# A change to a kernel

A Trainium2 kernel in raw Bass. Each change is traced through the code before it is run; then its result is given, and at the end why.

## The inputs

From the reference program:

~~~python
kernel_name = 'mk_sandwich_d1_jaxref_r4_1c79d3'
~~~

The reference program's inputs, by name, type and shape:

~~~text
L0_attn_hidden_states: float32 [4, 1024, 256]
L0_attn_Wq: float32 [256, 256]
L0_attn_Wk: float32 [256, 256]
L0_attn_fc1_w: float32 [16, 1]
L0_attn_fc1_b: float32 [16]
L0_attn_fc2_w: float32 [256, 16]
L0_attn_fc2_b: float32 [256]
L0_ffn_gate_w: float32 [256, 8]
L0_ffn_gate_b: float32 [8]
L0_ffn_w1: float32 [8, 256, 1024]
L0_ffn_b1: float32 [8, 1024]
L0_ffn_w2: float32 [8, 1024, 256]
L0_ffn_b2: float32 [8, 256]
~~~

## The kernel

This version passes the check below. Parts that the changes do not touch are left out, as marked.

~~~python
from contextlib import ExitStack
import numpy as np
import concourse.bass as bass
from concourse import mybir
F32 = mybir.dt.float32
F32R = mybir.dt.float32r
BF16 = mybir.dt.bfloat16
I32 = mybir.dt.int32
U32 = mybir.dt.uint32
ALU = mybir.AluOpType
ACT = mybir.ActivationFunctionType
AX_X = mybir.AxisListType.X
P = 128
# ... lines 14 to 16 left out
B, L, D = 4, 1024, 256
NT = B * L
KC = D // P
TB = L // P
TT = NT // P
INNER = 16
HK = INNER + 1
HID = 64
NE, F = 8, 1024
FC = F // P
TM = 256
TPE = NT // TM
MAXG = 2 * NT // TM + NE
AHEAD = 2
SG = 4
EARLY = 2
SPLITS = 4
WQ = FC * D // SPLITS
STEPS = TT // SG
REGION = NT + TM
XW = D + 4
ONE = 1
C_END, C_TILES, C_ROW = 0, NE, 2 * NE
TAB = MAXG + 2 * TPE + 1
C_ALL = C_ROW + TAB
# ... lines 42 to 48 stand in the diff
HID_LINKS = 3
MID_LINKS = RSQRT_LINKS + 1 + 1 + RSQRT_LINKS
FIRST = 6
ROUTE_LINKS = 11
def hold(eng, sem, value, passed):
    eng.wait_ge(sem, value)
    eng.sem_inc(passed, 1)
# ... lines 56 to 66 left out
def rsqrt(ch, out, var, work):
    dve = ch.eng
    v, y, t = work
    ch(dve.tensor_scalar(v, var, EPS, None, ALU.add))
    ch(dve.tensor_scalar(y.bitcast(I32), v.bitcast(I32), -0.5, RSQRT_MAGIC, ALU.mult, ALU.add))
    ch(dve.tensor_tensor(t, y, y, ALU.mult))
    ch(dve.tensor_tensor(t, t, v, ALU.mult))
    ch(dve.tensor_scalar(out, t, 0.375, -1.25, ALU.mult, ALU.add))
    ch(dve.tensor_tensor(t, t, out, ALU.mult))
    ch(dve.scalar_tensor_tensor(out=y, in0=t, scalar=1.875, in1=y, op0=ALU.add, op1=ALU.mult))
    ch(dve.tensor_tensor(t, y, y, ALU.mult))
    ch(dve.scalar_tensor_tensor(out=t, in0=t, scalar=-0.5, in1=v, op0=ALU.mult, op1=ALU.mult))
    ch(dve.scalar_tensor_tensor(out=out, in0=t, scalar=1.5, in1=y, op0=ALU.add, op1=ALU.mult))
def build(nc, x_in, wqT, wkT, fc1_w, fc1_b, fc2_wT, fc2_b, low_rows, gate_w, gate_b, w1, b1T, w2, b2,
# ... lines 81 to 84 left out
    sum_y = nc.dram_tensor("sum_y", [NT + TM, D], F32).ap()
    with ExitStack() as ctx:
# ... lines 87 to 91 left out
        ident = sb("ident", [P, P], F32)
# ... lines 93 to 99 left out
        w_hi0 = sb("w_hi0", [P, 2, FC * D], F32R)
        w_lo0 = sb("w_lo0", [P, 2, FC * D], F32R)
# ... lines 102 to 104 left out
        xt = sb("xt", [P, TM // P, XW], F32)
        xrow = sb("xrow", [P, TB, XW], F32)
# ... lines 107 to 110 left out
        tile_in = sem("tile_in")
        b1_taken = sem("b1_taken")
        passed = sem("passed")
        def load_weights(sp, e, par):
            sp.dma_start(w_stage[par][:, 0, :].rearrange("p (k f) -> p k f", k=KC),
                         w1[bass.ds(e, 1), :, :].rearrange("e (k p) f -> p (e k) f", p=P)).then_inc(weights_in[par], 16)
            sp.dma_start(w_stage[par][:, 1, :].rearrange("p (c d) -> p c d", c=FC),
                         w2[bass.ds(e, 1), :, :].rearrange("e (c p) d -> p (e c) d", p=P)).then_inc(weights_in[par], 16)
        def send_rows(pool, which):
            for i in which:
                pool.indirect_dma_start(
                    out=sorted_x, out_offset=bass.IndirectOffsetOnAxis(ap=slot_i[:, i:i + 1], axis=0),
                    in_=xrow[:, i % TB, :], in_offset=None).then_inc(rows_sent, 16)
        def high_piece(act, e, par, i, q):
            act.activation(w_hi[par][:, i, q * WQ:(q + 1) * WQ], w_stage[par][:, i, q * WQ:(q + 1) * WQ],
                           ACT.Copy).then_inc(w_hi_ready[i], 1)
# ... lines 127 to 133 left out
        def take_b1(act, place, e, par):
            if type(place) is not int or place > 0:
                act.wait_ge(b1_taken, place)
            act.activation(b1_now[par][:], b1_all[:, bass.ds(e, 1), :].rearrange("p e c -> p (e c)"),
                           ACT.Copy).then_inc(b1_taken, 1)
        block = ctx.enter_context(nc.Block())
        with ExitStack() as actx:
# ... lines 141 to 168 left out
            gatew = sa("gatew", [P, KC, NE], F32)
# ... lines 170 to 190 left out
            x3T = sa("x3T", [P, KC, L], F32)
# ... lines 192 to 218 left out
            pT = pa("pT", [P, 2, 512], F32)
            pP = pa("pP", [P, 2, 512], F32)
            pS = pa("pS", [P, 4, 512], F32)
            pA = pS[:, :, :].rearrange("p b (u d) -> p (b u) d", d=D)
            pLogT = pP[0:NE]
            pLog = pT[:, 0, 0:TB * NE]
            pWord = pP[0:1, 0, 0:P]
            pRank = pP[:, 1, 0:TB * NE]
            pTot = pP[:, 1, TB * NE:2 * TB * NE]
        with ExitStack() as ectx:
            def se(name, shape, dt):
                return sb(name, shape, dt, ectx)
            def pe_sum(name, shape, dt):
                return ectx.enter_context(nc.psum_tensor(name, shape, dt))
            xeT_hi = se("xeT_hi", [P, KC, TM], F32R)
            xeT_lo = se("xeT_lo", [P, KC, TM], F32R)
            h = se("h", [P, FC, TM], F32)
            h_hi = se("h_hi", [P, FC, TM], F32R)
            h_lo = se("h_lo", [P, FC, TM], F32R)
            y = se("y", [P, TM // P, D], F32)
            tag = se("tag", [P, TM // P, 4], F32)
            warm = se("warm", [P, NE], F32)
            wa = se("wa", [P, TM // P], F32)
            wb = se("wb", [P, TM // P], F32)
# ... lines 243 to 251 stand in the diff
        w_hi, w_lo = (w_hi0, w_hi1), (w_lo0, w_lo1)
        x_first = [sem("x_first0"), sem("x_first1")]
        x_second = sem("x_second")
# ... lines 255 to 258 left out
        b2_in = sem("b2_in")
# ... lines 260 to 270 left out
        qk_ready = sem("qk_ready")
# ... lines 272 to 286 left out
        x3_ready = sem("x3_ready")
        x3_turned = sem("x3_turned")
        x3T_ready = sem("x3T_ready")
        logitsT_done = sem("logitsT_done")
# ... lines 291 to 297 left out
        ranks_read = sem("ranks_read")
        rows_ready = sem("rows_ready")
# ... lines 300 to 307 left out
        tile_turned = sem("tile_turned")
        tag_saved = sem("tag_saved")
        xeT_hi_ready = sem("xeT_hi_ready")
        xeT_ready = sem("xeT_ready")
        l1_done = sem("l1_done")
        h_ready = sem("h_ready")
        h_hi_ready = sem("h_hi_ready")
        h_split = sem("h_split")
        l2_done = sem("l2_done")
        tag_link = sem("tag_link")
        y_added = sem("y_added")
        y_ready = sem("y_ready")
        y_meant = sem("y_meant")
        y_sent = sem("y_sent")
        y_left = sem("y_left")
        busy_link = sem("busy_link")
        busiest_known = sem("busiest_known")
# ... lines 325 to 334 stand in the diff
            for e in experts:
                end = eng.value_load(steer[0:1, C_END + e:C_END + e + 1], min_val=e * REGION,
                                     max_val=e * REGION + NT)
                eng.dma_start(sorted_x[bass.ds(end, TM), :].rearrange("(p a) c -> p a c", p=P),
                              fill[:]).then_inc(ends_filled, 16)
        @block.sync
        def _(sp):
# ... lines 342 to 345 left out
            sp.dma_start(ident[:], ident_c).then_inc(ident_in, 16)
# ... lines 347 to 350 left out
            for dst, src in ((fc1w[:], fc1_w.rearrange("i o -> o i").to_broadcast([P, INNER])),
                             (fc1b[:], fc1_b.rearrange("(o i) -> o i", o=1).to_broadcast([P, INNER])),
                             (gatew[:], gate_w.rearrange("(k p) e -> p k e", p=P)),
# ... lines 354 to 363 left out
            for b in range(2, B):
                sp.dma_start(x_all[:, b * TB:(b + 1) * TB, :],
                             x_rows[b * L:(b + 1) * L, :].rearrange("(t p) d -> p t d", p=P)).then_inc(x_rest, 16)
            sp.dma_start(b2_all[:].rearrange("p e d -> p (e d)"),
                         b2.rearrange("e d -> (e d)").rearrange("(o n) -> o n", o=1).to_broadcast([P, NE * D])
                         ).then_inc(b2_in, 16)
            sp.wait_ge(pool_set, 8)
            sp.dma_start(sum_y.rearrange("(t p) d -> p t d", p=P),
# ... lines 372 to 374 left out
            sp.wait_ge(busiest_known, 1)
            e0 = busiest(sp)
            load_weights(sp, e0, 0)
            load_weights(sp, (e0 + 1) & (NE - 1), 1)
            sp.wait_ge(rows_sent, AHEAD * BATCH_SENT)
            for g in range(AHEAD):
                if g > 0:
                    sp.wait_ge(tile_turned, g)
                    sp.wait_ge(tag_saved, g)
                sp.dma_start(xt[:], sorted_x[bass.ds(e0 * REGION + g * TM, TM), :].rearrange("(a p) c -> p a c", p=P)
# ... lines 385 to 402 stand in the diff
            pool.memset(ones[:], 1.0).then_inc(pool_set, 1)
            pool.memset(hid[:], 0.0).then_inc(pool_set, 1)
            pool.memset(fill[:], 0.0).then_inc(pool_set, 1)
# ... lines 406 to 411 left out
            with pool.Fori(0, B - 1) as b:
                hold(pool, rows_ready, b + 1, passed)
                send_rows(pool, range(2 * TB))
# ... lines 415 to 425 stand in the diff
            def norm_x(b):
                act.wait_ge(xn_stats, b + 1)
                act.wait_ge(xn_turned, b * 4)
# ... lines 429 to 431 left out
            def turn_hi(b):
                act.wait_ge(projected, b * 8)
                for n in range(2 * KC):
                    h, k = n // KC, n % KC
                    act.wait_ge(xn_turned, b * 4 + n + 1)
                    act.activation(xT_hi[:, k, h * 512:(h + 1) * 512], pT[:, n % 2, :],
                                   ACT.Copy).then_inc(xT_hi_ready, 1)
            def take_qk(b, roped_before, split_from=8):
                act.wait_ge(roped, 2 * roped_before)
                for n in range(8):
                    h, i, m = n // 4, (n // 2) % 2, n % 2
                    act.wait_ge(projected, b * 8 + n + 1)
                    act.activation(qk[:, i, m, h * 512:(h + 1) * 512], pP[:, n % 2, :],
                                   ACT.Copy).then_inc(qk_ready, 1)
# ... lines 446 to 450 left out
            def sum_exps(b, tiles):
                act.wait_ge(hid_ready, b + ONE)
                for t in tiles:
# ... lines 454 to 456 left out
                    act.activation(probs[:, 0:n],
                                   pS[:, 2 * (t % 2):2 * (t % 2) + 2, :].rearrange("p b n -> p (b n)")[:, 0:n],
                                   ACT.Exp, scale=1.0 / D ** 0.5,
                                   accum_out=osum[:, t:t + 1]).then_inc(summed, 1)
            def take_hid(c):
                act.wait_ge(hid_turned, c + 1 + ONE)
                act.activation(hidT[:].rearrange("p g n -> p (g n)"), pT[:, 0, :],
# ... lines 464 to 470 stand in the diff
                for bk in range(4):
# ... lines 472 to 494 stand in the diff
                    act.activation(logitsT[:, h, :], pLogT[:, h, :], ACT.Identity,
                                   bias=gateb[:, 0:1]).then_inc(logitsT_ready, 1)
            def weigh(c):
# ... lines 498 to 512 left out
                sum_exps(j + 1, range(FIRST, TB))
            with act.Fori(0, B - 2) as j:
                batch(j)
# ... lines 516 to 528 stand in the diff
            inner_ahead(1)
        @block.tensor
        def _(pe):
            pe.sem_inc(hid_turned, ONE)
            pe.sem_inc(l2_done, ONE)
            def turn_x(b):
                for n in range(2 * KC):
                    h, k = n // KC, n % KC
                    if n >= 2:
                        pe.wait_ge(xT_ready, b * 4 + n - 1)
                    for u in range(4):
# ... lines 540 to 542 left out
                        mm = pe.transpose(pT[:, n % 2, u * P:(u + 1) * P], xn[:, t, k * P:(k + 1) * P], ident[:])
                    mm.then_inc(xn_turned, 1)
            def project(b, routed):
                pe.wait_ge(ranks_read, routed + ONE)
                for n in range(8):
                    h, i, m = n // 4, (n // 2) % 2, n % 2
                    pe.wait_ge(xT_ready, b * 4 + 2 * (h + 1))
                    if n >= 2:
                        pe.wait_ge(qk_ready, b * 8 + n - 1)
                    tok = slice(h * 512, (h + 1) * 512)
                    mo = slice(m * P, (m + 1) * P)
                    for k in range(KC):
                        for w, x in ((wqk_lo, xT_hi), (wqk_hi, xT_hi), (wqk_hi, xT_lo)):
                            mm = pe.matmul(pP[:, n % 2, :], w[:, k, i, mo], x[:, k, tok],
                                           start=(k == 0 and w is wqk_lo), stop=(k == KC - 1 and x is xT_lo))
                    mm.then_inc(projected, 1)
            def score(b, tiles):
                pe.wait_ge(attn_added, b * TB)
                for t in tiles:
# ... lines 562 to 566 left out
                    for a in range(0, keys, 512):
                        n = min(512, keys - a)
                        bank = pS[:, 2 * (t % 2) + a // 512, :]
                        last = a + n == keys
                        for m in range(KC):
                            mm = pe.matmul(bank[:, 0:n], qkr[:, 0, m, t * P:(t + 1) * P],
                                           qkr[:, 1, m, a:a + n], start=(m == 0), stop=(m == KC - 1 and not last))
                        if last:
                            mm = pe.matmul(bank[:, n - P:n], identb[:], mask[:], start=False, stop=True)
                    mm.then_inc(scored, 1)
            def attention_mlp(c):
                pe.wait_ge(hid_ready, c + 1 + ONE)
                for g in range(TB // 2):
                    mm = pe.transpose(pT[:, 0, g * P:(g + 1) * P],
                                      hid[:, 2 * g:2 * g + 2, :].rearrange("p t h -> p (t h)"), ident[:])
                mm.then_inc(hid_turned, 1)
                pe.wait_ge(hidT_ready, c + 1)
                pe.wait_ge(summed, (c + 1) * TB)
                for g in range(TB // 2):
                    for j in range(2):
                        rows = slice(HID * j, HID * j + 3 * HK)
                        mm = pe.matmul(pA[:, 4 * j + g, :], hidT[rows, g, :], fc2_parts[rows, :],
                                       start=True, stop=True)
                    if g % 2 == 1:
                        mm.then_inc(mlp_done, 1)
            def turn_ahead(g):
# ... lines 593 to 648 stand in the diff
                    mm = pe.transpose(pLog[:, t * NE:(t + 1) * NE], logitsT[:, t // 4, t % 4 * P:(t % 4 + 1) * P],
                                      ident[0:NE, 0:NE])
                mm.then_inc(logits_done, 1)
# ... lines 652 to 665 left out
            with pe.Fori(0, B - 1) as j:
                attention_mlp(j)
                turn_x(j + 1)
                project(j + 1, j)
                gate(j, j + 2)
# ... lines 671 to 688 stand in the diff
            dve.sem_inc(ranks_read, ONE)
            dve.sem_inc(h_split, ONE)
            dve.sem_inc(y_added, ONE)
# ... lines 692 to 696 left out
            def scale_x(b):
                hold(dve, x_measured, b + 1, passed)
# ... lines 699 to 707 left out
            def turn_lo(b, pieces=range(2 * KC)):
                for n in pieces:
                    h, k = n // KC, n % KC
                    dve.wait_ge(xT_hi_ready, b * 4 + n + 1)
                    tok = slice(h * 512, (h + 1) * 512)
                    dve.tensor_tensor(xT_lo[:, k, tok], pT[:, n % 2, :], xT_hi[:, k, tok].bitcast(F32),
                                      ALU.subtract).then_inc(xT_ready, 1)
            def rope(call, b, taken, n0, n1):
                dve.wait_ge(qk_ready, taken)
# ... lines 717 to 729 left out
            def hidden(c):
# ... lines 731 to 736 left out
                ch(dve.tensor_tensor(hid16[:], hid16[:],
                                     fc1b[:].rearrange("p (o i) -> p o i", o=1).to_broadcast([P, TB, INNER]),
                                     ALU.add))
# ... lines 740 to 742 left out
                dve.scalar_tensor_tensor(out=lo, in0=hid16[:], scalar=0.0, in1=hi.bitcast(F32),
                                         op0=ALU.max, op1=ALU.subtract).then_inc(hid_ready, 1)
# ... lines 745 to 753 left out
                for t in range(TB):
                    s = dve.bn_aggr(mmv[:, t, :], mstats[:, t, :])
                return s
# ... lines 757 to 767 stand in the diff
                dve.tensor_copy(h_hi[:, cs, :], h[:, cs, :]).then_inc(h_hi_ready, 1)
                dve.wait_ge(h_hi_ready, 4 * g + bk + 1)
# ... lines 770 to 790 stand in the diff
                dve.wait_ge(y_added, 2 * g + i + 1 + ONE)
# ... lines 792 to 798 stand in the diff
                dve.wait_ge(busy_link, 1)
                dve.max(most[:], held[:]).then_inc(busy_link, 1)
                dve.wait_ge(busy_link, 2)
                dve.max_index(busy_i[:], most[:], held[:]).then_inc(busiest_known, 1)
            def mid(c, ahead=False):
# ... lines 804 to 807 left out
                for t in range(TB):
                    xt = x_all[:, c * TB + t, :]
                    s = dve.scalar_tensor_tensor(out=xt, in0=pA[:, 4 * (t % 2) + t // 2, :],
                                                 scalar=mrstd[:, 0, t:t + 1], in1=xt,
                                                 op0=ALU.mult, op1=ALU.add).then_inc(attn_added, 1)
                hold(dve, attn_added, (c + 1) * TB, passed)
                for t in range(TB):
# ... lines 815 to 821 stand in the diff
                dve.scalar_tensor_tensor(out=mshift[:], in0=mmv[:, :, 0], scalar=-1.0, in1=mrstd[:, 1, :],
                                         op0=ALU.mult, op1=ALU.mult).then_inc(x3_stats, 1)
                ch.end()
            def route(c):
                ch = Chain(dve, route_link, c, ROUTE_LINKS, passed)
                hold(dve, logits_done, c + 1, passed)
# ... lines 828 to 834 left out
                dve.tensor_tensor(gdiff[:], top8[:, :, 1], top8[:, :, 0], ALU.subtract).then_inc(gdiff_ready, 1)
# ... lines 836 to 842 left out
                dve.tensor_tensor(chosen[:], onehot[:, 0], onehot[:, 1], ALU.add).then_inc(chosen_ready, 1)
                dve.wait_ge(rows_left, c + ONE)
                dve.wait_ge(x3_ready, (c + 1) * TB)
                dve.tensor_copy(xrow[:, :, D], ids[:, bass.ds(c * TB, TB)])
                dve.tensor_copy(xrow[:, :, D + 1], idxf[:, 0, :])
# ... lines 848 to 852 left out
                dve.tensor_tensor(pos[:], pRank.rearrange("p (t e) -> p t e", e=NE),
                                  carry[:, :, 0:TB].rearrange("p e t -> p t e"), ALU.add).then_inc(ranks_read, 1)
                dve.tensor_copy(scan_in[:, :, 0:1], carry[:, :, TB:TB + 1])
                dve.wait_ge(ranks_read, c + 1 + ONE)
# ... lines 857 to 864 left out
                dve.tensor_tensor(xrow[:, :, D + 3], gexp[:], xrow[:, :, D + 2],
                                  ALU.mult).then_inc(rows_ready, 1)
                ch.end()
            def first_rows(e0):
# ... lines 869 to 871 left out
                dve.tensor_scalar(row0[:, 0:1], row0[:, 0:1], float(AHEAD * TM), None, ALU.add).then_inc(row0_link, 1)
            def steer_table(e0):
                n = [0]
                def ch(ins):
                    n[0] += 1
                    ins.then_inc(steer_link, 1)
                    dve.wait_ge(steer_link, n[0])
# ... lines 879 to 894 left out
                dve.scalar_tensor_tensor(out=steer[:, C_TILES:C_TILES + NE], in0=base[0:1, :], scalar=32.0,
                                         in1=tiles[0:1, :], op0=ALU.mult, op1=ALU.add).then_inc(steer_ready, 1)
# ... lines 897 to 909 left out
                dve.scalar_tensor_tensor(out=gword[:], in0=gcol[:, 2:3], scalar=gcol[:, 3:4],
                                         in1=gcol[:, 1:2], op0=ALU.mult, op1=ALU.add).then_inc(words_ready, 1)
# ... lines 912 to 920 left out
            dve.tensor_tensor(wqk_lo[:], wqk, wqk_hi[:].bitcast(F32), ALU.subtract).then_inc(set_up, 1)
# ... lines 922 to 936 left out
            dve.tensor_copy(identb[:], ident[:]).then_inc(set_up, 1)
# ... lines 938 to 943 left out
            for j in range(2):
                rows = slice(HID * j, HID * j + 3 * HK)
                dve.bn_stats(fc2_stats[rows, :], fc2[rows, :]).then_inc(fc2_link, 1)
                dve.wait_ge(fc2_link, 3 * j + 1)
                dve.bn_aggr(fc2_mv[rows, :], fc2_stats[rows, :]).then_inc(fc2_link, 1)
                dve.wait_ge(fc2_link, 3 * j + 2)
                dve.tensor_scalar(fc2c[rows, :], fc2[rows, :], fc2_mv[rows, 0:1], None,
                                  ALU.subtract).then_inc(fc2_link, 1)
                dve.wait_ge(fc2_link, 3 * j + 3)
                dve.tensor_copy(fc2_hi[rows, :], fc2c[rows, :]).then_inc(set_up, 1)
            dve.wait_ge(set_up, 6)
            for j in range(2):
                rows = slice(HID * j, HID * j + 3 * HK)
                dve.scalar_tensor_tensor(out=fc2_parts[rows, :], in0=fc2_hi[rows, :].bitcast(F32),
                                         scalar=lowrow[rows, 0:1], in1=fc2c[rows, :],
                                         op0=ALU.mult, op1=ALU.add).then_inc(set_up, 1)
            rope(1, 0, 8, L // 2, L)
            dve.wait_ge(x_rest, 16 * (B - 2))
# ... lines 962 to 966 left out
            def batch(j, more):
# ... lines 968 to 973 left out
                turn_lo(j + 1, range(0, 2))
                aggregate_attn(j)
                turn_lo(j + 1, range(2, 4))
# ... lines 977 to 980 left out
                else:
                    split_ahead(range(5))
                route(j)
# ... lines 984 to 1012 stand in the diff
        y_tiles = sum_y[0:NT, :].rearrange("(p t) d -> p t d", p=P)
        def load_sums(sp, s):
            sp.dma_start(y_sum[s], y_tiles[:, s * SG:(s + 1) * SG, :]).then_inc(sum_in[s], 16)
        def is_last(e):
            return type(e) is int and e == NE - 1
        def over_tiles(eng, e0, start, first, none, tile):
            def expert(pair, par):
                e = pair * 2 + par
                both = eng.value_load(steer[0:1, bass.ds(C_TILES + e, 1)], min_val=0, max_val=(MAXG + AHEAD) * 32 + TPE)
                n, base = both & 31, both >> 5
                who = (e0 + e) & (NE - 1) if e0 is not None else None
# ... lines 1024 to 1043 left out
        def _(sp):
# ... lines 1045 to 1047 left out
            def load_tile(sp, word):
                hold(sp, rows_sent, (word & 1) * BATCH_SENT + (B - 1) * BATCH_SENT, passed)
                hold(sp, ends_filled, (word & 1) * END_SENT + ONE, passed)
                sp.dma_start(xt[:], sorted_x[bass.ds(word >> 1, TM), :].rearrange("(a p) c -> p a c", p=P)
                             ).then_inc(tile_in, 16)
# ... lines 1053 to 1057 left out
            def tile(e, who, par, g):
                word = tile_word(sp, g + 2 - AHEAD)
                hold(sp, tile_turned, g + 2, passed)
                hold(sp, tag_saved, g + 2, passed)
                load_tile(sp, word)
            e0 = busiest(sp)
            sp.wait_ge(steer_ready, 2)
            word = tile_word(sp, 0)
            sp.wait_ge(tile_turned, AHEAD)
            sp.wait_ge(tag_saved, AHEAD)
# ... lines 1068 to 1070 left out
            sp.wait_ge(tile_turned, AHEAD + 1)
            sp.wait_ge(tag_saved, AHEAD + 1)
            load_tile(sp, word)
            both = sp.value_load(steer[0:1, C_TILES + NE - 1:C_TILES + NE], min_val=0, max_val=(MAXG + AHEAD) * 32 + TPE)
# ... lines 1075 to 1077 left out
            sp.wait_ge(y_left, (both >> 5) + (both & 31) + ONE)
            hold(sp, tile_in, ((both >> 5) + (both & 31)) * 16 + 32, passed)
            for i in range(2):
                sp.wait_ge(w_split[i], NE)
            for s in range(EARLY):
                load_sums(sp, s)
        @block.gpsimd
        def _(pool):
            pool.wait_ge(steer_ready, 2)
# ... lines 1087 to 1093 stand in the diff
            over_tiles(pool, None, None, first, None, tile)
        @block.scalar
        def _(act):
            def turn_hi(g):
                act.wait_ge(tile_turned, g + 1)
                act.activation(xeT_hi[:], pX[:], ACT.Copy).then_inc(xeT_hi_ready, 1)
            def take_bank(par, g, bk):
                act.wait_ge(l1_done, 4 * g + bk + 1)
                for i in range(2):
                    c = 2 * bk + i
                    a = act.activation(h[:, c, :], pL[:, bk, i * TM:(i + 1) * TM], ACT.Gelu,
                                       bias=b1_now[par][:, c:c + 1])
                a.then_inc(h_ready, 1)
            def tile(e, who, par, g):
                act.wait_ge(b1_taken, e + 1)
                act.wait_ge(h_split, 4 * g + ONE)
# ... lines 1110 to 1112 left out
            def first(e, who, pair, par, g):
                act.activation(warm[:, bass.ds(e, 1)], iota_e[:, 0:1], ACT.Gelu)
# ... lines 1115 to 1119 left out
                act.wait_ge(h_split, 4 * g + ONE)
# ... lines 1121 to 1125 left out
                if not is_last(e):
                    act.wait_ge(l2_done, 2 * g + ONE)
                    for q in range(SPLITS):
                        high_piece(act, e + 1, 1 - par, 1, q)
                    take_b1(act, e + 1, (e0 + e + 1) & (NE - 1), 1 - par)
            def none(e, who, pair, par, base):
                if not is_last(e):
                    act.wait_ge(weights_in[1 - par], (pair + par + 1) * 32)
                    act.wait_ge(l2_done, 2 * base + ONE)
# ... lines 1135 to 1137 left out
                    take_b1(act, e + 1, (e0 + e + 1) & (NE - 1), 1 - par)
            e0 = busiest(act)
            act.wait_ge(steer_ready, 2)
            turn_hi(AHEAD)
# ... lines 1142 to 1153 stand in the diff
                hi, lo = w_hi[par], w_lo[par]
                pe.wait_ge(xeT_ready, g + 1)
                for bk in range(4):
                    for i in range(2):
                        c = 2 * bk + i
                        for k in range(KC):
                            col = slice(k * F + c * P, k * F + (c + 1) * P)
                            for w, x in ((lo, xeT_hi), (hi, xeT_hi), (hi, xeT_lo)):
# ... lines 1162 to 1168 stand in the diff
                    if c % 2 == 0:
                        pe.wait_ge(h_split, 4 * g + c // 2 + 1 + ONE)
                    for i in range(TM // P):
                        rows = slice(i * P, (i + 1) * P)
                        for s, w in ((h_lo, hi), (h_hi, hi), (h_hi, lo)):
                            mm = pe.matmul(pY[:, i, 0:D], s[:, c, rows], w[:, 1, c * D:(c + 1) * D],
                                           start=(c == 0 and s is h_lo), stop=(c == FC - 1 and w is lo))
                        if c == FC - 1:
                            mm.then_inc(l2_done, 1)
# ... lines 1178 to 1192 stand in the diff
                dve.tensor_copy(h_hi[:, cs, :], h[:, cs, :]).then_inc(h_hi_ready, 1)
                dve.wait_ge(h_hi_ready, 4 * g + bk + 1)
                dve.tensor_tensor(h_lo[:, cs, :], h[:, cs, :], h_hi[:, cs, :].bitcast(F32),
                                  ALU.subtract).then_inc(h_split, 1)
            def weigh_rows(who, g):
                dve.wait_ge(y_left, g + ONE)
                dve.wait_ge(tag_saved, g + 1)
                ch = Chain(dve, tag_link, g, TAG_LINKS)
                me = iota_e[:, bass.ds(who, 1)]
                dve.tensor_copy(dest[:], tag[:, :, 0])
                dve.scalar_tensor_tensor(out=wa[:], in0=tag[:, :, 1], scalar=me, in1=tag[:, :, 2],
                                         op0=ALU.is_equal, op1=ALU.mult)
                ch(dve.scalar_tensor_tensor(out=wb[:], in0=tag[:, :, 1], scalar=me, in1=tag[:, :, 3],
                                            op0=ALU.not_equal, op1=ALU.mult))
                ch(dve.tensor_tensor(weight[:], wa[:], wb[:], ALU.add))
                ch.end()
            def take_rows(who, g, i):
                dve.wait_ge(l2_done, 2 * g + i + 1 + ONE)
                dve.scalar_tensor_tensor(out=y[:, i, :], in0=pY[:, i, 0:D], scalar=1.0,
                                         in1=b2_all[:, bass.ds(who, 1), :].rearrange("p e d -> p (e d)"),
                                         op0=ALU.mult, op1=ALU.add,
                                         accum_out=y_mean[:, i:i + 1]).then_inc(y_added, 1)
                dve.wait_ge(y_added, 2 * g + i + 1 + ONE)
                dve.tensor_scalar(y_mean[:, i:i + 1], y_mean[:, i:i + 1], 1.0 / D, None,
                                  ALU.mult).then_inc(y_meant, 1)
                dve.wait_ge(y_meant, 2 * g + i + 1)
                dve.tensor_scalar(y[:, i, :], y[:, i, :], y_mean[:, i:i + 1], weight[:, i:i + 1],
                                  ALU.subtract, ALU.mult).then_inc(y_ready, 1)
            def tile(e, who, par, g):
                dve.wait_ge(l2_done, 2 * g + ONE)
                for bk in range(4):
                    split_bank(g, bk)
                weigh_rows(who, g)
                turn_lo(g + 1)
                for i in range(TM // P):
                    take_rows(who, g, i)
            def first(e, who, pair, par, g):
                dve.wait_ge(l2_done, 2 * g + ONE)
# ... lines 1231 to 1234 left out
                for bk in range(4):
                    split_bank(g, bk)
# ... lines 1237 to 1239 left out
                turn_lo(g + 1)
# ... lines 1241 to 1247 left out
            def none(e, who, pair, par, base):
                if not is_last(e):
                    dve.wait_ge(weights_in[1 - par], (pair + par + 1) * 32)
                    for i in range(2):
                        for q in range(SPLITS):
# ... lines 1253 to 1259 stand in the diff
                return sb(name, shape, dt, octx)
            def sm(name):
                return sem(name, octx)
            z = [so(f"z{s}", [P, SG, D], F32) for s in range(STEPS)]
# ... lines 1264 to 1277 left out
            def _(sp):
                for s in range(EARLY, STEPS):
# ... lines 1280 to 1324 left out
def constants():
    inv = np.float32(32.0) ** (-np.arange(0, D, 2, dtype=np.float32) / np.float32(D))
    ang = np.arange(L, dtype=np.float32)[None, :] * inv.astype(np.float32)[:, None]
    row, col = np.arange(P)[:, None], np.arange(P)[None, :]
# ... lines 1329 to 1363 left out
~~~

## The check

Each version is built for the chip and then run in the instruction-level simulator with its race detector on. The run must end, and the outputs must be finite and agree with the reference within bounds. A version can fail by a data race, a semaphore race, a deadlock, NaN or inf, wrong values, a read of memory that it has not written, or a refusal by the build. The simulator fills memory that was never written with NaN and refuses most reads of bytes that still belong to an earlier tile.

## Change 1, to the kernel above

~~~diff
--- before.py
+++ after.py
@@ -42,7 +42,7 @@
 BATCH_SENT = 2 * TB * 16
 SP_ENDS = 4
 END_SENT = NE * 16
-SEND_FIRST = 9
+SEND_FIRST = (6, 8, 11)
 RSQRT_LINKS = 10
 LN1_LINKS = 1 + RSQRT_LINKS
 ROPE_LINKS = 3
@@ -243,9 +243,13 @@
             weight = se("weight", [P, TM // P], F32)
             dest = se("dest", [P, TM // P], I32)
             y_mean = se("y_mean", [P, TM // P], F32)
-            se("pad_weights1", [P, 2 * D - 56], F32)
+            weight_ahead = se("weight_ahead", [P, TM // P], F32)
+            dest_ahead = se("dest_ahead", [P, TM // P], I32)
+            se("pad_weights1", [P, 2 * D - 60], F32)
             w_hi1 = se("w_hi1", [P, 2, FC * D], F32R)
             w_lo1 = se("w_lo1", [P, 2, FC * D], F32R)
+            se("pad_rows_ahead", [P, 2 * D + 16], F32)
+            y_ahead = se("y_ahead", [P, TM // P, D], F32)
             pL = pe_sum("pL", [P, 4, 512], F32)
             pX = pe_sum("pX", [P, KC, TM], F32)
             pY = pe_sum("pY", [P, 2, 512], F32)
@@ -325,10 +329,25 @@
         row0_link = sem("row0_link")
         CONSTS = 6 + 12
         TAG_LINKS = 2
-        pXa = pS[:, 0, :].rearrange("p (k n) -> p k n", k=KC)
-        pYa = pS[:, 1:3, :]
-        def l1_bank(bk):
-            return pS[:, 3 if bk % 2 == 0 else 0, :]
+        pXa = [pT[:, i, :].rearrange("p (k n) -> p k n", k=KC) for i in (1, 0)]
+        pYa = [pT[:, 1, :].rearrange("p (i d) -> p i d", d=D), pS[:, 1:3, 0:D]]
+        weights_ahead = [weight_ahead, weight]
+        dests_ahead = [dest_ahead, dest]
+        ys_ahead = [y_ahead, y]
+        def l1_bank(g, bk):
+            return pP[:, 1 - bk % 2, :] if g == 0 else pS[:, bk, :]
+        def turn_rows(pe, g):
+            pe.wait_ge(tile_in, 16 * (g + 1))
+            for k in range(KC):
+                for i in range(TM // P):
+                    mm = pe.transpose(pX[:, k, i * P:(i + 1) * P], xt[:, i, k * P:(k + 1) * P], ident[:])
+            mm.then_inc(tile_turned, 1)
+        def lower_rows(dve, g, turned):
+            dve.wait_ge(xeT_hi_ready, g + 1)
+            dve.tensor_tensor(xeT_lo[:], turned, xeT_hi[:].bitcast(F32), ALU.subtract).then_inc(xeT_ready, 1)
+        def save_tag(dve, g):
+            dve.wait_ge(tile_in, 16 * (g + 1))
+            dve.tensor_copy(tag[:], xt[:, :, D:XW]).then_inc(tag_saved, 1)
         def busiest(eng):
             return eng.value_load(busy_i[0:1, 0:1].bitcast(I32), min_val=0, max_val=NE - 1)
         def fill_ends(eng, experts):
@@ -385,18 +404,17 @@
                              ).then_inc(tile_in, 16)
             sp.wait_ge(ends_ready, 1)
             fill_ends(sp, range(SP_ENDS))
-        def scatter_rows(pool, i):
+        def scatter_rows(pool, i, rows, to):
             pool.indirect_dma_start(
-                out=sum_y, out_offset=bass.IndirectOffsetOnAxis(ap=dest[:, i:i + 1], axis=0),
-                in_=y[:, i, :], in_offset=None,
+                out=sum_y, out_offset=bass.IndirectOffsetOnAxis(ap=to[:, i:i + 1], axis=0),
+                in_=rows[:, i, :], in_offset=None,
                 compute_op=ALU.add).then_inc(y_sent, 16)
         @block.gpsimd
         def _(pool):
             def scatter_ahead(pool, g):
                 for i in range(TM // P):
                     pool.wait_ge(y_ready, 2 * g + i + 1)
-                    scatter_rows(pool, i)
-                hold(pool, y_sent, (g + 1) * 32, y_left)
+                    scatter_rows(pool, i, ys_ahead[g], dests_ahead[g])
             pool.sem_inc(rows_left, ONE)
             for dst, src in ((cos_sb, cos_t), (sin_sb, sin_t), (mask, mask_c), (tri, tri_c)):
                 pool.dma_start(dst[:], src).then_inc(tables_in, 16)
@@ -415,11 +433,15 @@
                 hold(pool, rows_sent, (b + 1) * BATCH_SENT, rows_left)
             pool.sem_inc(y_left, ONE)
             pool.wait_ge(sums_cleared, 16)
+            pool.wait_ge(rows_ready, B)
+            send_rows(pool, range(SEND_FIRST[0]))
             scatter_ahead(pool, 0)
-            pool.wait_ge(rows_ready, B)
-            send_rows(pool, range(SEND_FIRST))
+            send_rows(pool, range(SEND_FIRST[0], SEND_FIRST[1]))
             scatter_ahead(pool, 1)
-            send_rows(pool, range(SEND_FIRST, 2 * TB))
+            send_rows(pool, range(SEND_FIRST[1], SEND_FIRST[2]))
+            for g in range(EARLY):
+                hold(pool, y_sent, (g + 1) * 32, y_left)
+            send_rows(pool, range(SEND_FIRST[2], 2 * TB))
         @block.scalar
         def _(act):
             act.sem_inc(gexp_ready, ONE)
@@ -464,7 +486,7 @@
                                ACT.Copy).then_inc(hidT_ready, 1)
             def turn_hi_ahead(g):
                 act.wait_ge(tile_turned, g + 1)
-                act.activation(xeT_hi[:], pXa, ACT.Copy).then_inc(xeT_hi_ready, 1)
+                act.activation(xeT_hi[:], pXa[g], ACT.Copy).then_inc(xeT_hi_ready, 1)
             def inner_ahead(g):
                 if g > 0:
                     act.wait_ge(h_split, 4 * g + ONE)
@@ -472,23 +494,27 @@
                     act.wait_ge(l1_done, 4 * g + bk + 1)
                     for i in range(2):
                         c = 2 * bk + i
-                        a = act.activation(h[:, c, :], l1_bank(bk)[:, i * TM:(i + 1) * TM], ACT.Gelu,
+                        a = act.activation(h[:, c, :], l1_bank(g, bk)[:, i * TM:(i + 1) * TM], ACT.Gelu,
                                            bias=b1_now[0][:, c:c + 1])
                     a.then_inc(h_ready, 1)
             def norm_x3(c, ahead=False):
                 act.wait_ge(x3_stats, c + 1)
                 act.wait_ge(rows_left, c + ONE)
-                for h in range(2):
+                def rows(h):
                     for t in range(4 * h, 4 * h + 4):
                         act.activation(xrow[:, t, 0:D], x_all[:, c * TB + t, :], ACT.Identity,
                                        bias=mshift[:, t:t + 1],
                                        scale=mrstd[:, 1, t:t + 1]).then_inc(x3_ready, 1)
+                rows(0)
+                if ahead:
+                    rows(1)
+                for h in range(2):
+                    if h == 1 and not ahead:
+                        rows(1)
                     for k in range(KC):
                         act.wait_ge(x3_turned, c * 4 + KC * h + k + 1)
                         act.activation(x3T[:, k, h * 512:(h + 1) * 512], pT[:, k, :],
                                        ACT.Copy).then_inc(x3T_ready, 1)
-                if ahead:
-                    turn_hi_ahead(1)
                 act.wait_ge(logits_done, c)
                 for h in range(2):
                     act.wait_ge(logitsT_done, c * 2 + h + 1)
@@ -516,13 +542,14 @@
             batch(B - 2, 2)
             for piece in range(6, 2 * SPLITS):
                 high_piece(act, 0, 0, piece // SPLITS, piece % SPLITS)
+            turn_hi_ahead(0)
             take_hid(B - 1)
             act.activation(warm[:, 0:1], iota_e[:, 0:1], ACT.Gelu)
             act.wait_ge(busiest_known, 1)
             take_b1(act, 0, busiest(act), 0)
-            turn_hi_ahead(0)
             act.wait_ge(b1_taken, 1)
             inner_ahead(0)
+            turn_hi_ahead(1)
             norm_x3(B - 1, ahead=True)
             act.activation(warm[:, 1:2], iota_e[:, 0:1], ACT.Exp)
             weigh(B - 1)
@@ -593,56 +620,68 @@
                 pe.wait_ge(tile_in, 16 * (g + 1))
                 for k in range(KC):
                     for i in range(TM // P):
-                        mm = pe.transpose(pXa[:, k, i * P:(i + 1) * P], xt[:, i, k * P:(k + 1) * P], ident[:])
+                        mm = pe.transpose(pXa[g][:, k, i * P:(i + 1) * P], xt[:, i, k * P:(k + 1) * P], ident[:])
                 mm.then_inc(tile_turned, 1)
             def first_layer_ahead(g, banks):
                 pe.wait_ge(w_split[0], 1)
                 pe.wait_ge(xeT_ready, g + 1)
                 for bk in banks:
-                    if bk >= 2:
-                        pe.wait_ge(h_ready, 4 * g + bk - 1)
+                    if g == 0 and bk >= 2:
+                        pe.wait_ge(h_ready, bk - 1)
                     for i in range(2):
                         c = 2 * bk + i
                         for k in range(KC):
                             col = slice(k * F + c * P, k * F + (c + 1) * P)
                             for w, x in ((w_lo0, xeT_hi), (w_hi0, xeT_hi), (w_hi0, xeT_lo)):
-                                mm = pe.matmul(l1_bank(bk)[:, i * TM:(i + 1) * TM], w[:, 0, col], x[:, k, :],
+                                mm = pe.matmul(l1_bank(g, bk)[:, i * TM:(i + 1) * TM], w[:, 0, col], x[:, k, :],
                                                start=(k == 0 and w is w_lo0), stop=(k == KC - 1 and x is xeT_lo))
                     mm.then_inc(l1_done, 1)
-            def second_layer_ahead(g):
+            def second_chunk(g, c, i):
+                rows = slice(i * P, (i + 1) * P)
+                for s, w in ((h_lo, w_hi0), (h_hi, w_hi0), (h_hi, w_lo0)):
+                    mm = pe.matmul(pYa[g][:, i, :], s[:, c, rows], w[:, 1, c * D:(c + 1) * D],
+                                   start=(c == 0 and s is h_lo), stop=(c == FC - 1 and w is w_lo0))
+                if c == FC - 1:
+                    mm.then_inc(l2_done, 1)
+            def second_layer_rows(i):
                 pe.wait_ge(w_split[1], 1)
-                if g > 0:
-                    pe.wait_ge(y_added, 2 * g + ONE)
+                pe.wait_ge(h_split, 4 + ONE)
                 for c in range(FC):
+                    second_chunk(0, c, i)
+            def second_layer_ahead(chunks):
+                pe.wait_ge(h_ready, 4 + 3)
+                for c in chunks:
                     if c % 2 == 0:
-                        pe.wait_ge(h_split, 4 * g + c // 2 + 1 + ONE)
+                        pe.wait_ge(h_split, 4 + c // 2 + 1 + ONE)
                     for i in range(TM // P):
-                        rows = slice(i * P, (i + 1) * P)
-                        for s, w in ((h_lo, w_hi0), (h_hi, w_hi0), (h_hi, w_lo0)):
-                            mm = pe.matmul(pYa[:, i, 0:D], s[:, c, rows], w[:, 1, c * D:(c + 1) * D],
-                                           start=(c == 0 and s is h_lo), stop=(c == FC - 1 and w is w_lo0))
-                        if c == FC - 1:
-                            mm.then_inc(l2_done, 1)
+                        second_chunk(1, c, i)
+            def turn_x3(c, h):
+                for k in range(KC):
+                    if h == 1:
+                        pe.wait_ge(x3T_ready, c * 4 + k + 1)
+                    for u in range(4):
+                        t = 4 * h + u
+                        if k == 0:
+                            pe.wait_ge(x3_ready, c * TB + t + 1)
+                        mm = pe.transpose(pT[:, k, u * P:(u + 1) * P], xrow[:, t, k * P:(k + 1) * P], ident[:])
+                    mm.then_inc(x3_turned, 1)
+            def gate_half(c, h):
+                for k in range(KC):
+                    pe.wait_ge(x3T_ready, c * 4 + KC * h + k + 1)
+                    mm = pe.matmul(pLogT[:, h, :], gatew[:, k, :], x3T[:, k, h * 512:(h + 1) * 512],
+                                   start=(k == 0), stop=(k == KC - 1))
+                mm.then_inc(logitsT_done, 1)
             def gate(c, fronts, ahead=False):
-                for h in range(2):
-                    for k in range(KC):
-                        if h == 1:
-                            pe.wait_ge(x3T_ready, c * 4 + k + 1)
-                        for u in range(4):
-                            t = 4 * h + u
-                            if k == 0:
-                                pe.wait_ge(x3_ready, c * TB + t + 1)
-                            mm = pe.transpose(pT[:, k, u * P:(u + 1) * P], xrow[:, t, k * P:(k + 1) * P], ident[:])
-                        mm.then_inc(x3_turned, 1)
-                    if h == 0:
-                        pe.wait_ge(qk_ready, fronts * 8)
-                    elif ahead:
-                        turn_ahead(1)
-                    for k in range(KC):
-                        pe.wait_ge(x3T_ready, c * 4 + KC * h + k + 1)
-                        mm = pe.matmul(pLogT[:, h, :], gatew[:, k, :], x3T[:, k, h * 512:(h + 1) * 512],
-                                       start=(k == 0), stop=(k == KC - 1))
-                    mm.then_inc(logitsT_done, 1)
+                turn_x3(c, 0)
+                if ahead:
+                    first_layer_ahead(1, range(2, 3))
+                    turn_x3(c, 1)
+                    gate_half(c, 0)
+                else:
+                    pe.wait_ge(qk_ready, fronts * 8)
+                    gate_half(c, 0)
+                    turn_x3(c, 1)
+                gate_half(c, 1)
                 for t in range(TB):
                     if t % 4 == 0:
                         hold(pe, logitsT_ready, c * 2 + t // 4 + 1, passed)
@@ -671,18 +710,23 @@
                 score(j + 1, range(FIRST))
                 rank(j)
                 score(j + 1, range(FIRST, TB))
+            turn_ahead(0)
             attention_mlp(B - 1)
+            pe.wait_ge(ranks_read, B - 1 + ONE)
+            first_layer_ahead(0, range(4))
+            turn_ahead(1)
             pe.wait_ge(attn_added, B * TB)
-            turn_ahead(0)
-            first_layer_ahead(0, range(4))
-            second_layer_ahead(0)
+            first_layer_ahead(1, range(2))
             gate(B - 1, B, ahead=True)
-            first_layer_ahead(1, range(2))
+            first_layer_ahead(1, range(3, 4))
+            second_layer_rows(0)
             rank(B - 1)
-            first_layer_ahead(1, range(2, 4))
+            second_layer_rows(1)
             pe.wait_ge(words_ready, 1)
             pe.matmul(pWord, gword[:], ident[:], start=True, stop=True).then_inc(words_turned, 1)
-            second_layer_ahead(1)
+            second_layer_ahead(range(6))
+            turn_rows(pe, AHEAD)
+            second_layer_ahead(range(6, FC))
         @block.vector
         def _(dve):
             dve.sem_inc(hid_ready, ONE)
@@ -757,11 +801,6 @@
             def aggregate_attn(c):
                 hold(dve, attn_measured, c + 1, passed)
                 aggregate().then_inc(attn_aggregated, 1)
-            def turn_lo_ahead(g):
-                dve.wait_ge(xeT_hi_ready, g + 1)
-                dve.tensor_tensor(xeT_lo[:], pXa, xeT_hi[:].bitcast(F32), ALU.subtract).then_inc(xeT_ready, 1)
-                dve.wait_ge(tile_in, 16 * (g + 1))
-                dve.tensor_copy(tag[:], xt[:, :, D:XW]).then_inc(tag_saved, 1)
             def split_bank(g, bk):
                 cs = slice(2 * bk, 2 * bk + 2)
                 dve.wait_ge(h_ready, 4 * g + bk + 1)
@@ -770,21 +809,19 @@
                 dve.tensor_tensor(h_lo[:, cs, :], h[:, cs, :], h_hi[:, cs, :].bitcast(F32),
                                   ALU.subtract).then_inc(h_split, 1)
             def weigh_rows_ahead(g, e0):
-                if g > 0:
-                    dve.wait_ge(y_left, g + ONE)
                 dve.wait_ge(tag_saved, g + 1)
                 ch = Chain(dve, tag_link, g, TAG_LINKS)
                 me = iota_e[:, bass.ds(e0, 1)]
-                dve.tensor_copy(dest[:], tag[:, :, 0])
+                dve.tensor_copy(dests_ahead[g][:], tag[:, :, 0])
                 dve.scalar_tensor_tensor(out=wa[:], in0=tag[:, :, 1], scalar=me, in1=tag[:, :, 2],
                                          op0=ALU.is_equal, op1=ALU.mult)
                 ch(dve.scalar_tensor_tensor(out=wb[:], in0=tag[:, :, 1], scalar=me, in1=tag[:, :, 3],
                                             op0=ALU.not_equal, op1=ALU.mult))
-                ch(dve.tensor_tensor(weight[:], wa[:], wb[:], ALU.add))
+                ch(dve.tensor_tensor(weights_ahead[g][:], wa[:], wb[:], ALU.add))
                 ch.end()
             def take_rows_ahead(g, i, e0):
                 dve.wait_ge(l2_done, 2 * g + i + 1 + ONE)
-                dve.scalar_tensor_tensor(out=y[:, i, :], in0=pYa[:, i, 0:D], scalar=1.0,
+                dve.scalar_tensor_tensor(out=ys_ahead[g][:, i, :], in0=pYa[g][:, i, :], scalar=1.0,
                                          in1=b2_all[:, bass.ds(e0, 1), :].rearrange("p e d -> p (e d)"),
                                          op0=ALU.mult, op1=ALU.add,
                                          accum_out=y_mean[:, i:i + 1]).then_inc(y_added, 1)
@@ -792,7 +829,8 @@
                 dve.tensor_scalar(y_mean[:, i:i + 1], y_mean[:, i:i + 1], 1.0 / D, None,
                                   ALU.mult).then_inc(y_meant, 1)
                 dve.wait_ge(y_meant, 2 * g + i + 1)
-                dve.tensor_scalar(y[:, i, :], y[:, i, :], y_mean[:, i:i + 1], weight[:, i:i + 1],
+                dve.tensor_scalar(ys_ahead[g][:, i, :], ys_ahead[g][:, i, :], y_mean[:, i:i + 1],
+                                  weights_ahead[g][:, i:i + 1],
                                   ALU.subtract, ALU.mult).then_inc(y_ready, 1)
             def find_busiest():
                 dve.tensor_tensor(held[:], carry[:, :, TB], regions[:, 0, :], ALU.subtract).then_inc(busy_link, 1)
@@ -815,7 +853,8 @@
                     s = dve.bn_stats(mstats[:, t, :], x_all[:, c * TB + t, :])
                 ch(s, own=True)
                 if ahead:
-                    turn_lo_ahead(0)
+                    lower_rows(dve, 1, pXa[1])
+                    save_tag(dve, 1)
                 ch(aggregate())
                 rsqrt(ch, mrstd[:, 1, :], mmv[:, :, 1], work)
                 dve.wait_ge(x3_ready, c * TB)
@@ -984,29 +1023,32 @@
             with dve.Fori(0, B - 2) as j:
                 batch(j, True)
             batch(B - 2, False)
+            dve.wait_ge(busiest_known, 1)
+            dve.wait_ge(b2_in, 16)
+            e0 = busiest(dve)
+            save_tag(dve, 0)
+            weigh_rows_ahead(0, e0)
             hidden(B - 1)
             split_ahead(range(5, 2 * SPLITS))
+            lower_rows(dve, 0, pXa[0])
             stats_attn(B - 1)
             aggregate_attn(B - 1)
             mid(B - 1, ahead=True)
-            dve.wait_ge(busiest_known, 1)
-            dve.wait_ge(b2_in, 16)
-            e0 = busiest(dve)
             for bk in range(4):
                 split_bank(0, bk)
-            weigh_rows_ahead(0, e0)
-            for i in range(TM // P):
-                take_rows_ahead(0, i, e0)
             first_rows(e0)
-            turn_lo_ahead(1)
             route(B - 1)
             steer_table(e0)
             dve.wait_ge(l2_done, 2 + ONE)
-            for bk in range(4):
-                split_bank(1, bk)
+            for i in range(TM // P):
+                take_rows_ahead(0, i, e0)
+                for bk in range(2 * i, 2 * i + 2):
+                    split_bank(1, bk)
             weigh_rows_ahead(1, e0)
+            lower_rows(dve, AHEAD, pX[:])
             for i in range(TM // P):
                 take_rows_ahead(1, i, e0)
+            save_tag(dve, AHEAD)
         y_sum = [w_stage[s // 4][:].rearrange("p i f -> p (i f)")[:, s % 4 * SG * D:(s % 4 + 1) * SG * D]
                  .rearrange("p (t d) -> p t d", d=D) for s in range(STEPS)]
         sum_in = [sem(f"sum_in{s}") for s in range(STEPS)]
@@ -1087,7 +1129,7 @@
             def tile(e, who, par, g):
                 for i in range(TM // P):
                     hold(pool, y_ready, 2 * g + i + 1, passed)
-                    scatter_rows(pool, i)
+                    scatter_rows(pool, i, y, dest)
                 hold(pool, y_sent, (g + 1) * 32, y_left)
             def first(e, who, pair, par, g):
                 tile(e, who, par, g)
@@ -1142,12 +1184,6 @@
             over_tiles(act, None, None, first, none, tile)
         @block.tensor
         def _(pe):
-            def turn(g):
-                pe.wait_ge(tile_in, 16 * (g + 1))
-                for k in range(KC):
-                    for i in range(TM // P):
-                        mm = pe.transpose(pX[:, k, i * P:(i + 1) * P], xt[:, i, k * P:(k + 1) * P], ident[:])
-                mm.then_inc(tile_turned, 1)
             def start(e, pair, par, base):
                 hold(pe, w_split[0], e + 1, passed)
             def tile(e, who, par, g):
@@ -1162,7 +1198,7 @@
                                 mm = pe.matmul(pL[:, bk, i * TM:(i + 1) * TM], w[:, 0, col], x[:, k, :],
                                                start=(k == 0 and w is lo), stop=(k == KC - 1 and x is xeT_lo))
                     mm.then_inc(l1_done, 1)
-                turn(g + 1)
+                turn_rows(pe, g + 1)
                 pe.wait_ge(w_split[1], e + 1)
                 pe.wait_ge(y_added, 2 * g + ONE)
                 for c in range(FC):
@@ -1178,15 +1214,12 @@
             def first(e, who, pair, par, g):
                 tile(e, who, par, g)
             pe.wait_ge(steer_ready, 2)
-            turn(AHEAD)
             over_tiles(pe, None, start, first, None, tile)
         @block.vector
         def _(dve):
             def turn_lo(g):
-                dve.wait_ge(xeT_hi_ready, g + 1)
-                dve.tensor_tensor(xeT_lo[:], pX[:], xeT_hi[:].bitcast(F32), ALU.subtract).then_inc(xeT_ready, 1)
-                dve.wait_ge(tile_in, 16 * (g + 1))
-                dve.tensor_copy(tag[:], xt[:, :, D:XW]).then_inc(tag_saved, 1)
+                lower_rows(dve, g, pX[:])
+                save_tag(dve, g)
             def split_bank(g, bk):
                 cs = slice(2 * bk, 2 * bk + 2)
                 dve.wait_ge(h_ready, 4 * g + bk + 1)
@@ -1253,7 +1286,6 @@
                             low_piece(dve, e + 1, 1 - par, i, q)
             e0 = busiest(dve)
             dve.wait_ge(steer_ready, 2)
-            turn_lo(AHEAD)
             over_tiles(dve, e0, None, first, none, tile)
         with ExitStack() as octx:
             def so(name, shape, dt):
~~~

### Trace

1. Diff, in order.
- `SEND_FIRST` becomes (6, 8, 11).
- `weight_ahead` and `dest_ahead` (8 B each) are added and `pad_weights1` loses 16 B. A 2112 B pad and `y_ahead` (2048 B) follow `w_lo1`.
- `pXa`, `pYa` and `l1_bank` now depend on g. `turn_rows`, `lower_rows` and `save_tag` become shared helpers.
- `scatter_rows` takes its buffers. `scatter_ahead` loses its `hold` on `y_sent`.
- Pool sends rows 0..5, scatters tile 0, sends 6..7, scatters tile 1, sends 8..10, holds `y_sent` twice, then sends 11..15.
- ACT: `turn_hi_ahead(0)` moves before `take_hid`, `turn_hi_ahead(1)` moves after `inner_ahead(0)`, and the row order in `norm_x3` changes.
- PE: the ahead sequence is reordered, and `turn_rows(AHEAD)` sits inside layer 2 of tile 1.
- DVE: tag and weights of tile 0 move early. `lower_rows(AHEAD)` and `save_tag(AHEAD)` move ahead of the tile loop.

2. PSUM map. `pT` is banks 0-1, `pP` 2-3, `pS` 4-7. In the expert phase `pL` is 0-3, `pX` is 4 and `pY` is 5-6. The views become `pXa` = banks 1 and 0, layer 1 of tile 0 = banks 3,2,3,2, layer 1 of tile 1 = banks 4..7, and `pYa` = bank 1, then banks 5-6.

3. Does layer 1 of tile 0 overwrite live `pP`? `pe.wait_ge(ranks_read, B - 1 + ONE)` asks 4, which is the initial 1 plus three routes. The logits reads were awaited through `logitsT_ready`. For bk 2 and 3, `h_ready` must be 1 and 2, so bank 3 and then bank 2 has been read. Closed.

4. Does `turn_ahead(1)` clobber bank 0? `attention_mlp` waited `hidT_ready`, so ACT had read it. Tile 1 needs `tile_turned` 1 and `tag_saved` 1, and the early `save_tag(dve, 0)` supplies the second. The new `xeT_hi` is written after `tile_turned` 2, hence after layer 1 of tile 0, because the Trainium skill (TensorE page) states that matmuls complete in program order. `lower_rows(dve, 1, ...)` waits `xeT_hi_ready` 2, which protects `xeT_lo` too.

5. Layer 1 of tile 1 writes banks 4..7 after `attn_added` B*TB, so the `pA` reads are over. It has `xeT_ready` 2, so both `pXa` banks are free for `turn_x3`. In `turn_x3(c, 1)` each bank waits for `x3T_ready` c*4+k+1. ACT writes all eight rows first when `ahead`, so the PE does not stall for row 4. In the other branch both engines keep the old order.

6. Can DVE read `pYa[0]` while PE writes its other half? Both halves lie in bank 1. `dve.wait_ge(l2_done, 2 + ONE)` asks 3, which is both halves done, before `take_rows_ahead(0, 0)`. The groups i=0 and i=1 run one after the other, so the second start clears bits only after the first group is complete. This also closes the overwrite of `h_hi` and `h_lo` by `split_bank(1, bk)`.

7. Layer 2 of tile 1 writes banks 5-6, which held layer 1 banks 1 and 2. `pe.wait_ge(h_ready, 4 + 3)` means ACT has read bk 0, 1 and 2. Bank 7 may still be being read, but it is different. `turn_rows` writes bank 4, already read. The loop's first tile waits `xeT_ready` 3, so DVE is past its reads of bank 1, and `y_added` 5 covers banks 5-6.

8. New names. `dest_ahead` and `weight_ahead` are written by `weigh_rows_ahead(0, e0)`, with `ch.end()` before use. `y_ahead` is filled by the first `scalar_tensor_tensor`. Early writes of `xeT_hi`, `tag` and `wa` reuse attention storage whose declarations are left out, so nothing can be claimed against them.

9. Is there a cycle around tile 2? DVE now waits `xeT_hi_ready` 3 before `take_rows_ahead(1, ...)`. That needs `tile_turned` 3 and `tile_in` 48. The load holds `rows_sent` at `(word & 1) * BATCH_SENT + (B - 1) * BATCH_SENT`. If the flag were 1, all rows must be sent, but Pool sends 8..15 only after `y_ready` 4, which DVE gives after that wait. That would close a cycle. With flag 0, three batches suffice. The tile holds rows 512..767 of the busiest expert, whose average share after three batches is 768, so flag 0 is likely. The flag's computation is left out, so this remains a conditional risk.

10. Pool and `y_sent`. Before, each `scatter_ahead` ended in `hold(pool, y_sent, (g + 1) * 32, y_left)`, so tile 1's scatters could not start until tile 0's two had brought 32. Now four scatters go out: tile 0 gives +16 and +16, and tile 1 gives +16 and +16. Only then comes `hold(pool, y_sent, 32, y_left)`, followed by the one at 64. Can different increments meet 32? `scatter_ahead(1)` waits only `y_ready` 3 and 4, which come from DVE and say nothing of tile 0's DMA completion. If one tile 0 scatter is slow, 32 can be composed of the other one and a tile 1 scatter. The DMA page of the Trainium skill states that two DMAs through one engine are not ordered in completion, and warns that a shared semaphore lets a later DMA's increments fill an earlier wait. Nothing orders tile 1's increments after the wait at 32.

11. Does a later line rescue the data? The hold at 64 is complete, since it needs all four. The loop's first use is `dve.wait_ge(y_left, g + ONE)` with g=2, asking 3, so `y` and `dest` are reused only after both holds. Data is safe, but the wait at 32 itself stays ambiguous. Other printed DMA semaphores avoid this: `load_weights` is awaited at the total of 32, batches are held whole, and `sum_in` is one per slot.

12. Does tile 1's scatter-add collide with tile 0's? Both tiles are of one expert, in which a token occurs once, so destination rows differ. The separate `y`, `dest` and weight buffers keep the sources apart.

13. Weighing. The PSUM reuse is closed by `h_ready` 7, `l2_done` 3 and `xeT_ready`. The flag-dependent cycle of step 9 is only possible. The wait at 32 with 64 in flight exists whatever the routing, since no line separates the two scatter pairs. The forecast is a semaphore race on `y_sent`. The doubt is whether the checker credits the Pool queue with an order between its scatters.

Verdict before the run: it fails with a semaphore race (chance of passing: 46 in 100).

### Result

The version failed with a semaphore race.

~~~text
SemaphoreRace: Pool (I-314) waits for semaphore $179 y_sent >= 32, which can be met by Pool (I-285) (incremented it to 16), Pool (I-289) (incremented it to 32) and also by Pool (I-299) (incremented it to 48), Pool (I-303) (incremented it to 64): on hardware the wait may pass after either.
~~~

## Trying a fix

Step 10 found this fault. Pool I-314 is the `hold` at 32; I-285 and I-289 are tile 0's scatters, and I-299 and I-303 are tile 1's, outstanding beside them. Making both passes of that loop ask the total of 64 keeps the overlap and the two `y_left` increments.

~~~diff
--- before.py
+++ after.py
@@ -441,5 +441,5 @@
             send_rows(pool, range(SEND_FIRST[1], SEND_FIRST[2]))
             for g in range(EARLY):
-                hold(pool, y_sent, (g + 1) * 32, y_left)
+                hold(pool, y_sent, EARLY * 32, y_left)
             send_rows(pool, range(SEND_FIRST[2], 2 * TB))
         @block.scalar
~~~

Four scatters add 16 each, so 64 needs all of them, and tile 2's scatters are issued after the wait. `y_left` still reaches 3, which DVE asks before reusing `y` and `dest`; no printed line needs it at 2. The message's increments to 48 and 64 suggest that step 9's cycle did not close, since `y_ready` 4 comes after DVE's wait for tile 2. A race in left-out storage or in the later tile loop could still be hidden. Chance of passing: 82 in 100.

The patched version passed the check.

The run confirms that with both holds at `EARLY * 32` the check reports no race and the run ends; it was not run on a chip. The patch cures the fault: no wait is left that part of the four increments can meet. All four scatters may still be in flight together. Only the first `y_left` increment comes later, and no printed line waits for it alone. The second hold is now redundant as a wait and serves as the increment. No other printed place needs mending.

## Why change 1 failed

The rule, from the message and the DMA page of the Trainium skill: a wait must not be met by increments of a later DMA when they are ordered neither after the wait nor after the increments that it counts. In the earlier kernel the hold inside `scatter_ahead` kept tile 1's scatters behind tile 0's completion.

On a chip the wait could pass early, as the skill page warns of shared semaphores. Yet the first printed consumer in the tile loop, `dve.wait_ge(y_left, g + ONE)` with g=2, asks 3, hence both holds, and the one at 64 is complete. By the printed code no data is harmed; not run on a chip.

The trace in hindsight. The forecast was right, and step 10 decided it. Step 11 rightly kept the data safe through 64. Step 13's doubt, whether the checker "credits the Pool queue with an order between its scatters", is settled for their increments of `y_sent`: it does not. Step 9 rested on the left-out computation of the flag `word & 1` and on a guess about the routing; the patched version also sends rows 8 to 15 after `scatter_ahead(pool, 1)`, so that order remains there and the check passed. Step 8 left the reuse of attention storage open, and the patched version shows no fault there under the check.

To carry over. When waits on a DMA semaphore are moved past later DMAs that increment it, count at each wait every increment that is not ordered after it: a value below their total can be met by the wrong ones, unless the increments that it does not count are ordered after those that it counts.
